# A change to a kernel

A Trainium2 kernel in raw Bass. Each change is traced through the code before it is run; then its result is given, and at the end why.

## The inputs

From the reference program:

~~~python
kernel_name = 'mk_dlrm_tower_d1_rec_r8_af98e5'
~~~

The reference program's inputs, by name, type and shape:

~~~text
dense_ctx: float32 [2048, 16]
ids: int32 [2048, 8]
tbl_0: float32 [1250, 1024]
tbl_1: float32 [1000, 1024]
tbl_2: float32 [1250, 1024]
tbl_3: float32 [1250, 1024]
tbl_4: float32 [1250, 1024]
tbl_5: float32 [1250, 1024]
tbl_6: float32 [1250, 1024]
tbl_7: float32 [12500, 1024]
W_top1: float32 [1040, 512]
b_top1: float32 [512]
W_top2: float32 [512, 256]
b_top2: float32 [256]
W_top3: float32 [256, 1]
L0_rec_Wn1: float32 [1024, 1024]
L0_rec_bn1: float32 [1024]
L0_rec_Wn2: float32 [1024, 1024]
L0_rec_bn2: float32 [1024]
L0_rec_Wa1: float32 [2048, 1024]
L0_rec_ba1: float32 [1024]
L0_rec_Wa2: float32 [1024, 1024]
L0_rec_ba2: float32 [1024]
L0_rec_Wo1: float32 [2048, 1024]
L0_rec_bo1: float32 [1024]
L0_rec_Wo2: float32 [1024, 1024]
L0_rec_bo2: float32 [1024]
L0_rec_not_idx: int32 [2]
L0_rec_and_pairs: int32 [2, 2]
L0_rec_or_pairs: int32 [1, 2]
~~~

## The kernel

This version passes the check below. Parts that the changes do not touch are left out, as marked.

~~~python
from contextlib import ExitStack
import concourse.bass as bass
from concourse import mybir
F32 = mybir.dt.float32
F32R = mybir.dt.float32r
I32 = mybir.dt.int32
U32 = mybir.dt.uint32
ALU = mybir.AluOpType
ACT = mybir.ActivationFunctionType
AX = mybir.AxisListType
P = 128
H = 1024
KB = H // P
N1, N2 = 512, 256
M1, M2 = N1 // P, N2 // P
BATCH = 2048
FIELDS = 8
DENSE = 16
# ... lines 19 to 22 left out
COLS = 256
WIDE = 512
FIELD_ORDER = [4, 5, 2, 3, 0, 1]
PIECES = {f: -(-VOCAB[f] // COLS) for f in FIELD_ORDER}
FIRST_PIECE, _at = {}, 0
for _f in FIELD_ORDER:
    FIRST_PIECE[_f] = _at
# ... lines 30 to 33 left out
CHUNK = 512
CHUNKS = BATCH // CHUNK
TILES = CHUNK // P
SOURCES = 3
# ... lines 38 to 41 left out
NCOLS = COL_WT3 + M2
def repeat(engine, first, count, body, period=2):
    rounds = count // period
    done = 0
    if rounds >= 2:
        with engine.Fori(0, rounds) as r:
            for s in range(period):
                body(r, first + s)
        done = rounds * period
    for i in range(first + done, first + count):
        body(0, i)
class Segment:
    def __init__(self, kind, weights, source, piece, units, target, bias=None, func=None):
        self.kind = kind
        self.weights = weights
        self.source, self.piece = source, piece
        self.units, self.target, self.bias, self.func = units, target, bias, func
        self.pieces_per_unit = 2 if kind == "columns" else 1
        self.groups_per_unit = {"rows": 4, "columns": 8, "fold": 2}[kind]
    def place(self, unit, group, piece):
        self.unit0, self.group0, self.piece0 = unit, group, piece
        self.unit_end = unit + self.units
        self.group_end = group + self.units * self.groups_per_unit
# ... lines 65 to 80 stand in the diff
    expected = sb("expected", [P, n], F32)
    field_no = sb("field_no", [P, FIELDS], F32)
    differ = sb("differ", [P, n], F32)
    differ_any = sb("differ_any", [P, 1], F32)
    hits = sb("hits", [P, npair, FIELDS], F32)
    processed = sb("processed", [P, FIELDS], F32)
    count = sb("count", [P, 1], F32)
    count_all = sb("count_all", [P, 1], F32)
    picks_landed = ctx.enter_context(nc.semaphore("picks_landed"))
    step = ctx.enter_context(nc.semaphore("structure_step"))
    with nc.Block() as block:
        @block.sync
        def _(sp):
# ... lines 94 to 99 stand in the diff
                dve.memset(expected[:, i:i + 1], float(v)).then_inc(step, 1)
            for f in range(FIELDS):
                dve.memset(field_no[:, f:f + 1], float(f)).then_inc(step, 1)
            at = n + FIELDS
            dve.wait_ge(picks_landed, 48)
            dve.tensor_copy(picks[:], picks_i[:]).then_inc(step, 1)
            dve.wait_ge(step, at + 1)
# ... lines 107 to 110 left out
            dve.wait_ge(step, at + 2 + npair)
# ... lines 112 to 114 left out
            dve.wait_ge(step, at + 4 + npair)
            dve.tensor_copy(flag[:], differ_any[:]).then_inc(step, 1)
            dve.tensor_scalar(remaining[:], processed[:], -1.0, 1.0, ALU.mult, ALU.add).then_inc(step, 1)
            dve.wait_ge(step, at + 6 + npair)
            dve.tensor_reduce(count[:], remaining[:], AX.X, ALU.add).then_inc(step, 1)
            dve.wait_ge(step, at + 7 + npair)
            dve.tensor_scalar(count_all[:], count[:], float(PAIRS), None, ALU.add).then_inc(step, 1)
# ... lines 122 to 128 stand in the diff
        dram = lambda name, shape: nc.dram_tensor(name, shape, F32, kind="Internal").ap()
        hidden_t = dram("hidden_t", [2 * PIECES[2], P, KB, COLS])
        tanh_t = dram("tanh_t", [2 * PIECES[2], P, KB, COLS])
        half = {f: dram(f"half_{f}", [PIECES[f] * COLS, H]) for f in FIELD_ORDER}
        w_hi, w_lo = sb("w_hi", [P, KB, H], F32R), sb("w_lo", [P, KB, H], F32R)
        z_hi, z_lo = sb("z_hi", [P, KB, N1], F32R), sb("z_lo", [P, KB, N1], F32R)
# ... lines 135 to 143 stand in the diff
        out_ring = small[:, 0:4, :]
        top_ring = small[:, 0:3, :]
        wt2 = small[:, 3:5, :].rearrange("p a b -> p (a b)").rearrange("p (k n) -> p k n", k=M1)
        wt1_dense = small[:, 5, :]
        dense_t = small[:, 6, :]
        identity = sb("identity", [P, P])
        columns = sb("columns", [P, NCOLS])
        b2 = sb("b2", [P, KB])
        bias1 = sb("bias1", [P, M1])
        ids = sb("ids", [P, CHUNKS, TILES * FIELDS], I32)
        ids_now = sb("ids_now", [P, 2, TILES * FIELDS], I32)
        bank = [ctx.enter_context(nc.psum_tensor(f"bank{i}", [P, WIDE], F32)) for i in range(8)]
        x_src = t["x_pieces"]
        segments = [
# ... lines 158 to 169 left out
        for s in segments:
            u, g, q = s.place(u, g, q)
        UNITS, GROUPS, ALL_PIECES = u, g, q
        STORED_GROUPS = segments[7].group_end
        made_by = {id(hidden_t): segments[2], id(tanh_t): segments[3]}
        last_of = {s.weights: s for s in segments}
# ... lines 176 to 181 stand in the diff
            BIASED[i] = n
            if s.bias:
# ... lines 184 to 193 stand in the diff
        products = sem("products")
        bank_free = sem("bank_free")
        fold_rounded = sem("fold_rounded")
# ... lines 197 to 202 left out
        b2_step = sem("b2_step")
        b2_product = sem("b2_product")
        top_landed = sem("top_landed")
        dense_landed = sem("dense_landed")
        dense_used = sem("dense_used")
        ids_ready = sem("ids_ready")
        looked_up = [sem(f"looked_up{i}") for i in range(4)]
        slot_taken = sem("slot_taken")
        added = sem("added")
        first_added = sem("first_added")
        relued = sem("relued")
        summed = sem("summed")
        and_summed = sem("and_summed")
        turned = sem("turned")
        turned_hi = sem("turned_hi")
        turned_lo = sem("turned_lo")
        h1_done, h1_out = sem("h1_done"), sem("h1_out")
        h1_used = sem("h1_used")
        h2_done, h2_out = sem("h2_done"), sem("h2_out")
        y_done, y_out = sem("y_done"), sem("y_out")
        y_stored = sem("y_stored")
        y_free = sem("y_free")
# ... lines 225 to 232 stand in the diff
                def load_weights(w, blocks):
                    for b in blocks:
                        n = block0[w] + b
                        if n >= 3:
                            sp.wait_ge(w_split, n - 2)
                        sp.dma_start(w_raw[:, n % 3], t["w_blocks"][n]).then_inc(w_landed[n % 3], 16)
                def load_piece(s, r, k):
                    q = s.piece0 + k
                    if not (isinstance(r, int) and q < 2):
                        sp.wait_ge(x_split, r * 2 + (q - 1))
                    made = made_by.get(id(s.source))
                    if made is not None:
                        unit = (s.piece + k) // 2
                        for ring in range(4):
# ... lines 247 to 255 stand in the diff
                    if first_of[w] is s and w + 1 < len(BLOCKS):
                        load_weights(w + 1, range(0, 3))
                    repeat(sp, 2, s.pieces - 2, lambda r, k: load_piece(s, r, k))
                    if i + 1 < len(segments):
                        for k in range(2):
                            load_piece(segments[i + 1], 0, k)
                    if last_of[w] is s and w + 1 < len(BLOCKS):
                        load_weights(w + 1, range(3, BLOCKS[w + 1]))
# ... lines 264 to 277 stand in the diff
                pool.memset(identity[:], 0.0).then_inc(identity_ready, 1)
                pool.wait_ge(identity_ready, 1)
# ... lines 280 to 304 stand in the diff
                pool.wait_ge(consts_landed, 16 * 2)
                for ring in range(4):
                    pool.wait_ge(stored[ring], 16 * STORED_GROUPS // 4)
                def lookup(slot, c, tile, fields):
                    pool.sem_inc(slot_taken, 1)
                    for j, f in enumerate(fields):
# ... lines 311 to 316 left out
                        ).then_inc(looked_up[slot], 16)
                def chunk(r, c):
                    pool.tensor_copy(ids_now[:, c % 2, :], ids[:, r * 2 + c, :]).then_inc(ids_ready, 1)
                    pool.wait_ge(ids_ready, r * 2 + (c + 1))
                    base = PER_CHUNK * (c + 1)
                    turned_at = lambda source, tile: r * (2 * PER_CHUNK) + (base + source * TILES * 2 + 2 * (tile + 1))
                    for tile in range(TILES):
                        if tile % 2 == 0:
                            pool.wait_ge(turned, r * (2 * PER_CHUNK) + (base - PER_CHUNK + AND * TILES * 2 + 2 * (2 + tile // 2 + 1)))
                        else:
                            pool.wait_ge(and_summed, r * 8 + 4 * c + (2 + tile // 2 + 1))
                        lookup(tile, c, tile, (6, 7))
                    for tile in range(TILES):
                        pool.wait_ge(turned, turned_at(REMAINING, tile))
                        lookup(tile, c, tile, (4, 5))
                    for tile in range(TILES):
                        for second, fields in enumerate(((0, 1), (2, 3))):
                            slot = (2 * tile + second) % 4
                            if tile < 2:
                                pool.wait_ge(turned, turned_at(OR, slot))
                            elif second:
                                pool.wait_ge(and_summed, r * 8 + 4 * (c + 1) + (tile - 2 + 1))
                            else:
                                pool.wait_ge(turned, turned_at(AND, tile - 2))
                            lookup(slot, c, tile, fields)
                repeat(pool, 0, CHUNKS, chunk)
            @block.scalar
            def _(act):
# ... lines 345 to 350 left out
                def evacuate(s, i, r, k, j):
                    per = s.groups_per_unit
                    g = s.group0 + k * per + j
                    ring = g % 4
                    act.wait_ge(products, r * (2 * per) + (g + 1))
                    if not (isinstance(r, int) and g < 4):
                        act.wait_ge(stored[ring], r * (16 * 2 * per // 4) + 16 * (g // 4))
                    if s.kind == "columns":
                        func, col = s.func
                        act.activation(out_ring[:, ring, :], bank[ring][:], func,
                                       bias=columns[:, col + j:col + j + 1]).then_inc(bank_free, 1)
                        dst = s.target.rearrange("(u a) p m c -> u m p a c", a=2)[r * 2 + k, j]
                        src = out_ring[:, ring, :].rearrange("p (a c) -> p a c", a=2)
                    else:
                        act.activation(out_ring[:, ring, :], bank[ring][:], ACT.Copy).then_inc(bank_free, 1)
                        side, tile = j // 2, j % 2
                        dst = rows_of(s.target)[r * 4 + (2 * k + tile), :, side * WIDE:(side + 1) * WIDE]
                        src = out_ring[:, ring, :]
                    if s.bias:
                        act.wait_ge(biased, r * (2 * per) + (BIASED[i] + k * per + j + 1))
# ... lines 371 to 376 stand in the diff
                    act.activation(w_hi[:, 2 * k + j, s.target * N1:(s.target + 1) * N1], bank[g % 4][:],
# ... lines 378 to 383 stand in the diff
                            for j in range(2):
                                fold(s, 0, k, j)
                        continue
                    if i == first_and:
                        act.wait_ge(biased, BIASED[i])
# ... lines 389 to 435 stand in the diff
                dve.sem_inc(turned_lo, 2)
                def split(s, r, k):
                    u = s.unit0 + k
                    buffer = u % 2
                    if not (isinstance(r, int) and u < 2):
                        per = s.groups_per_unit
                        if k >= 2:
                            dve.wait_ge(products, r * (2 * per) + (s.group0 + (k - 1) * per))
                        else:
                            before = segments[segments.index(s) - 1]
                            dve.wait_ge(products, before.group_end - (1 - k) * before.groups_per_unit)
                    for a in range(s.pieces_per_unit):
                        q = s.piece0 + k * s.pieces_per_unit + a
                        step = 2 * s.pieces_per_unit
                        cols = slice(a * COLS, (a + 1) * COLS)
                        dve.wait_ge(x_landed[q % 2], r * (16 * step // 2) + 16 * (q // 2 + 1))
                        dve.tensor_copy(x_hi[:, buffer, :, cols], x_raw[:, q % 2]).then_inc(x_rounded, 1)
                        dve.wait_ge(x_rounded, r * step + (q + 1))
                        dve.tensor_tensor(x_lo[:, buffer, :, cols], x_raw[:, q % 2], x_hi[:, buffer, :, cols],
                                          ALU.subtract).then_inc(x_split, 1)
# ... lines 456 to 463 left out
                def fold_lo(s, k):
                    for j in range(2):
                        g = s.group0 + k * 2 + j
                        cols = slice(s.target * N1, (s.target + 1) * N1)
                        dve.wait_ge(fold_rounded, g - segments[8].group0 + 1)
                        dve.tensor_tensor(w_lo[:, 2 * k + j, cols], bank[g % 4][:], w_hi[:, 2 * k + j, cols],
# ... lines 470 to 475 stand in the diff
                    def own(r, k):
                        if s.bias:
                            add_bias(s, i, r, k)
                        elif s.kind == "fold":
# ... lines 480 to 492 left out
                dve.scalar_tensor_tensor(out=b2[:], in0=columns[:, COL_BA2:COL_BA2 + KB], scalar=float(len(ANDS) // 2),
                                         in1=columns[:, COL_BO2:COL_BO2 + KB], op0=ALU.mult, op1=ALU.add).then_inc(b2_step, 1)
                dve.wait_ge(b2_step, 1)
                dve.tensor_copy(b2_parts[:, :, 0], b2[:]).then_inc(b2_step, 1)
                dve.wait_ge(b2_step, 2)
                dve.tensor_tensor(b2_parts[:, :, 1], b2[:], b2_parts[:, :, 0], ALU.subtract).then_inc(b2_step, 1)
                dve.wait_ge(b2_product, 1)
                dve.tensor_reduce(bias1[:], bank[7][:, 0:2 * M1].rearrange("p (m two) -> p m two", two=2),
# ... lines 501 to 515 stand in the diff
                            op.then_inc(summed, 1)
                        elif n == 0:
# ... lines 518 to 547 stand in the diff
                pe.sem_inc(dense_used, 1)
                def three_passes(out, stationary, moving, start, stop):
# ... lines 550 to 553 left out
                def unit(s, r, k):
                    per = s.groups_per_unit
                    buffer = (s.unit0 + k) % 2
                    pe.wait_ge(x_split, r * (2 * s.pieces_per_unit) + (s.piece0 + (k + 1) * s.pieces_per_unit))
                    for j in range(per):
                        g = s.group0 + k * per + j
                        pe.wait_ge(bank_free, r * (2 * per) + (g + 1))
                        if s.kind == "columns":
                            pe.wait_ge(w_split, block0[s.weights] + j + 1)
                        elif j == 0:
                            pe.wait_ge(w_split, block0[s.weights] + (KB // 2 if s.kind == "rows" else M1))
                        elif j == 2:
                            pe.wait_ge(w_split, block0[s.weights] + KB)
                        for kb in range(KB):
                            if s.kind == "columns":
                                cols = slice(j * P, (j + 1) * P)
                                stationary = w_hi[:, kb, cols], w_lo[:, kb, cols]
                                moving = x_hi[:, buffer, kb, :], x_lo[:, buffer, kb, :]
                            else:
                                side, tile = (j // 2, j % 2) if s.kind == "rows" else (0, j)
                                rows = slice(tile * P, (tile + 1) * P)
                                cols = slice(side * WIDE, (side + 1) * WIDE)
                                stationary = x_hi[:, buffer, kb, rows], x_lo[:, buffer, kb, rows]
                                moving = (w_hi[:, kb, cols], w_lo[:, kb, cols]) if s.kind == "rows" else (z_hi[:, kb, :], z_lo[:, kb, :])
                            last = three_passes(bank[g % 4][:], stationary, moving, kb == 0, kb == KB - 1)
                        last.then_inc(products, 1)
                for s in segments:
                    repeat(pe, 0, s.units, lambda r, k: unit(s, r, k))
                pe.wait_ge(b2_step, 3)
                for m in range(M1):
                    for kb in range(KB):
                        for part, z in enumerate((z_hi, z_lo)):
                            last = pe.matmul(bank[7][:, 2 * m:2 * m + 2], z[:, kb, m * P:(m + 1) * P], b2_parts[:, kb, :],
                                             start=(kb == 0 and part == 0), stop=(kb == KB - 1 and part == 1))
                last.then_inc(b2_product, 1)
                pe.wait_ge(bank_free, 4 + GROUPS)
# ... lines 590 to 620 stand in the diff
                            op.then_inc(dense_used, 1)
                    for kb in range(KB):
                        last = three_passes(bank[m][:], (hi[:, kb, cols], lo[:, kb, cols]),
                                            (x_hi[:, cb, kb, :], x_lo[:, cb, kb, :]), False,
# ... lines 625 to 654 stand in the diff
    def plain(w):
        return [w[r:min(r + P, w.shape[0]), :] for r in range(0, w.shape[0], P)]
    not_layers = [("not1", blocked(2), H), ("not2", blocked(3), H)]
    layers = (not_layers * len(NOTS)
              + [("and", blocked(4) + blocked(5), H)] * (len(ANDS) // 2)
              + [("or", blocked(0) + blocked(1), H)] * (len(ORS) // 2)
# ... lines 661 to 665 left out
    WRING = 3
# ... lines 667 to 672 left out
    with ExitStack() as ctx:
        sb = lambda name, shape, dt=F32: ctx.enter_context(nc.sbuf_tensor(name, shape, dt))
        sem = lambda name: ctx.enter_context(nc.semaphore(name))
# ... lines 676 to 680 left out
        weights = sb("weights", [P, WRING, H])
# ... lines 682 to 684 left out
        bias = {name: sb("row_" + name, [P, t[name].shape[0]]) for name in ("bn1", "bn2", "ba1", "bo1", "ba2", "bo2", "b_top1", "b_top2")}
# ... lines 686 to 688 left out
        turned_ps = ctx.enter_context(nc.psum_tensor("turned_ps", [P, 2 * KB * P], F32))
        out_ps = ctx.enter_context(nc.psum_tensor("out_ps", [P, H], F32))
# ... lines 691 to 706 left out
        y_tiles = t["y_rows"].rearrange("(n p) o -> n p o", p=P)
        dense_tiles = t["dense_ctx"].rearrange("(n p) d -> n p d", p=P)
# ... lines 709 to 714 stand in the diff
                with sp.Fori(0, NTILES) as i:
                    sp.wait_ge(tile_done, i + 1)
                    sp.dma_start(dense_sb[:], dense_tiles[i]).then_inc(dense_rows, 16)
                    n = 0
                    for _, blocks, width in layers:
                        for w in blocks:
# ... lines 721 to 723 left out
                            sp.wait_ge(w_used, i * WBLOCKS + (n + 1))
                            sp.dma_start(dst, w).then_inc(g_w_landed[n % WRING], 16)
                            n += 1
                sp.wait_ge(g_y_stored, 16 * NTILES)
            @block.gpsimd
            def _(pool):
# ... lines 730 to 733 left out
                pool.wait_ge(g_consts, 16 * (len(bias) + 1))
# ... lines 735 to 745 left out
            def _(act):
# ... lines 747 to 788 left out
            def _(dve):
# ... lines 790 to 792 left out
                with dve.Fori(0, NTILES) as i:
# ... lines 794 to 865 left out
                            dve.wait_ge(g_y_stored, i * 16 + 16)
                    dve.sem_inc(tile_done, 1)
# ... lines 868 to 880 stand in the diff
    full[:table.shape[0]] = table
    return full.reshape(n, COLS, KB, P).transpose(0, 3, 2, 1)
def _blocks(np, w):
    return w.reshape(KB, P, w.shape[1] // P, P).transpose(2, 1, 0, 3)
# ... lines 885 to 916 left out
    y = nc.dram_tensor("y_out", (BATCH, 1), F32, kind="ExternalOutput").ap()
# ... lines 918 to 922 left out
~~~

## The check

Each version is built for the chip and then run in the instruction-level simulator with its race detector on. The run must end, and the outputs must be finite and agree with the reference within bounds. A version can fail by a data race, a semaphore race, a deadlock, NaN or inf, wrong values, a read of memory that it has not written, or a refusal by the build. The simulator fills memory that was never written with NaN and refuses most reads of bytes that still belong to an earlier tile.

## Change 1, to the kernel above

~~~diff
--- before.py
+++ after.py
@@ -65,16 +65,33 @@
         self.pieces = self.units * self.pieces_per_unit
         self.piece_end = piece + self.pieces
         return self.unit_end, self.group_end, self.piece_end
-def read_structure(nc, ctx, not_idx, and_pairs, or_pairs):
+class FirstLoads:
+    def __init__(self, nc, ctx, t):
+        sem = lambda name: ctx.enter_context(nc.semaphore(name))
+        self.stage = ctx.enter_context(nc.sbuf_tensor("stage", [P, 4 * 2 * H], F32))
+        self.x_raw = self.stage[:, 0:2 * KB * COLS].rearrange("p (s k c) -> p s k c", s=2, k=KB)
+        self.w_raw = self.stage[:, 2 * KB * COLS:2 * KB * COLS + 3 * H].rearrange("p (s k c) -> p s k c", s=3, k=KB)
+        self.x_landed = [sem(f"x_landed{i}") for i in range(2)]
+        self.w_landed = [sem(f"w_landed{i}") for i in range(3)]
+        self.x_src, self.w_src = t["x_pieces"], t["w_blocks"]
+    def start(self, sp):
+        for k in range(3):
+            sp.dma_start(self.w_raw[:, k], self.w_src[k]).then_inc(self.w_landed[k], 16)
+            if k < 2:
+                sp.dma_start(self.x_raw[:, k], self.x_src[FIRST_PIECE[FIELD_ORDER[0]] + k]).then_inc(self.x_landed[k], 16)
+    def wait(self, sp):
+        for landed in self.x_landed + self.w_landed:
+            sp.wait_ge(landed, 16)
+def read_structure(nc, ctx, not_idx, and_pairs, or_pairs, first_loads):
     keep = lambda name, shape, dt: ctx.enter_context(nc.sbuf_tensor(name, shape, dt))
     flag = keep("flag", [P, 1], I32)
     picks_i = keep("picks_i", [P, len(STRUCTURE)], I32)
     remaining = keep("remaining", [P, FIELDS], F32)
     inv_count = keep("inv_count", [P, 1], F32)
     with ExitStack() as inner:
-        _read_structure(nc, inner, not_idx, and_pairs, or_pairs, picks_i, flag, remaining, inv_count)
+        _read_structure(nc, inner, not_idx, and_pairs, or_pairs, picks_i, flag, remaining, inv_count, first_loads)
     return picks_i, flag, remaining, inv_count
-def _read_structure(nc, ctx, not_idx, and_pairs, or_pairs, picks_i, flag, remaining, inv_count):
+def _read_structure(nc, ctx, not_idx, and_pairs, or_pairs, picks_i, flag, remaining, inv_count, first_loads):
     sb = lambda name, shape, dt: ctx.enter_context(nc.sbuf_tensor(name, shape, dt))
     n, npair = len(STRUCTURE), len(ANDS) + len(ORS)
     picks = sb("picks", [P, n], F32)
@@ -94,6 +111,7 @@
             sp.dma_start(picks_i[:, 0:2], not_idx.partition_broadcast(P)).then_inc(picks_landed, 16)
             sp.dma_start(picks_i[:, 2:6], and_pairs.rearrange("a b -> (a b)").partition_broadcast(P)).then_inc(picks_landed, 16)
             sp.dma_start(picks_i[:, 6:8], or_pairs.rearrange("a b -> (a b)").partition_broadcast(P)).then_inc(picks_landed, 16)
+            first_loads.start(sp)
         @block.vector
         def _(dve):
             for i, v in enumerate(STRUCTURE):
@@ -122,7 +140,7 @@
             dve.wait_ge(step, at + 8 + npair)
             dve.reciprocal(inv_count[:], count_all[:]).then_inc(step, 1)
             dve.wait_ge(step, at + 9 + npair)
-def table_path(nc, inv_count, t):
+def table_path(nc, inv_count, first_loads, t):
     with ExitStack() as ctx:
         sb = lambda name, shape, dt=F32: ctx.enter_context(nc.sbuf_tensor(name, shape, dt))
         sem = lambda name: ctx.enter_context(nc.semaphore(name))
@@ -135,9 +153,7 @@
         x_hi = sb("x_hi", [P, 2, KB, WIDE], F32R)
         x_lo = sb("x_lo", [P, 2, KB, WIDE], F32R)
         b2_parts = sb("b2_parts", [P, KB, 2], F32R)
-        stage = sb("stage", [P, 4 * 2 * H])
-        x_raw = stage[:, 0:2 * KB * COLS].rearrange("p (s k c) -> p s k c", s=2, k=KB)
-        w_raw = stage[:, 2 * KB * COLS:2 * KB * COLS + 3 * H].rearrange("p (s k c) -> p s k c", s=3, k=KB)
+        stage, x_raw, w_raw = first_loads.stage, first_loads.x_raw, first_loads.w_raw
         bias_row = stage[:, 7 * H:8 * H]
         looked = stage[:, :].rearrange("p (s two n) -> p s two n", s=4, two=2)
         small = sb("small", [P, 7, WIDE])
@@ -176,6 +192,7 @@
         first_of = {s.weights: s for s in reversed(segments)}
         BLOCKS = [KB] * 6 + [M1]
         block0 = [sum(BLOCKS[:i]) for i in range(len(BLOCKS) + 1)]
+        TOP = len(BLOCKS) - 1
         BIASED = {}
         n = 0
         for i, s in enumerate(segments):
@@ -184,10 +201,9 @@
                 n += s.units * s.groups_per_unit
         BIASED_ALL = n
         first_and = [s.bias for s in segments].index("ba1")
-        x_landed = [sem(f"x_landed{i}") for i in range(2)]
+        x_landed, w_landed = first_loads.x_landed, first_loads.w_landed
         x_rounded = sem("x_rounded")
         x_split = sem("x_split")
-        w_landed = [sem(f"w_landed{i}") for i in range(3)]
         w_scaled = sem("w_scaled")
         w_rounded = sem("w_rounded")
         w_split = sem("w_split")
@@ -225,8 +241,33 @@
         C_UNIT = UNITS % 2
         PER_CHUNK = SOURCES * TILES * 2
         REMAINING, OR, AND = range(SOURCES)
+        batch_steps = [("turn", 0, REMAINING, tile) for tile in range(TILES)]
+        for c in range(CHUNKS):
+            for source in range(SOURCES):
+                for m in range(M1):
+                    batch_steps.append(("multiply", c, source, m))
+                    if source < AND:
+                        batch_steps.append(("turn", c, source + 1, m))
+                    elif c + 1 < CHUNKS:
+                        batch_steps.append(("turn", c + 1, REMAINING, m))
+                    if source == AND and m:
+                        batch_steps.append(("top2", c, m - 1))
+                    if source == REMAINING and c and m == 0:
+                        batch_steps.append(("top2", c - 1, M1 - 1))
+                    if source == REMAINING and c and m == 2:
+                        batch_steps.append(("top3", c - 1))
+        batch_steps += [("top2", CHUNKS - 1, M1 - 1), ("top3", CHUNKS - 1)]
+        turns = [tuple(at) for name, *at in batch_steps if name == "turn"]
+        next_turn = dict(zip(turns, turns[1:]))
         def rows_of(dst):
             return dst.rearrange("(n p) c -> n p c", p=P)
+        def weight_parts(w, b):
+            hi, lo = (z_hi, z_lo) if w == TOP else (w_hi, w_lo)
+            cols = slice(b * P, (b + 1) * P)
+            return w_raw[:, (block0[w] + b) % 3], hi[:, :, cols], lo[:, :, cols]
+        def weights_lo(engine, w, b):
+            raw, hi, lo = weight_parts(w, b)
+            engine.tensor_tensor(lo, raw, hi, ALU.subtract).then_inc(w_split, 1)
         with nc.Block() as block:
             @block.sync
             def _(sp):
@@ -247,9 +288,6 @@
                             sp.wait_ge(stored[ring], r * (16 * 2) + 16 * (made.group0 + 8 * (unit + 1)) // 4)
                     sp.dma_start(x_raw[:, q % 2], s.source[r * 2 + (s.piece + k)]).then_inc(x_landed[q % 2], 16)
                 sp.sem_inc(y_free, 1)
-                load_weights(0, range(0, 3))
-                for k in range(2):
-                    load_piece(segments[0], 0, k)
                 load_weights(0, range(3, BLOCKS[0]))
                 for i, s in enumerate(segments):
                     w = s.weights
@@ -264,14 +302,17 @@
                 sp.wait_ge(stored[3], 16 * STORED_GROUPS // 4)
                 sp.dma_start(wt2, t["wt2"]).then_inc(top_landed, 16)
                 sp.dma_start(wt1_dense[0:DENSE, :], t["W_top1"][H:H + DENSE, :]).then_inc(top_landed, 16)
-                def chunk(r, c):
-                    sp.wait_ge(dense_used, r * 2 + (c + 1))
-                    sp.dma_start(dense_t[0:DENSE, :], t["dense_t"][r * 2 + c]).then_inc(dense_landed, 16)
-                    sp.wait_ge(y_out, r * 2 + (c + 1))
-                    sp.dma_start(t["y"][r * 2 + c], top_ring[0:1, 0, :]).then_inc(y_stored, 16)
-                    sp.wait_ge(y_stored, r * 32 + 16 * (c + 1))
+                def load_dense(c):
+                    sp.wait_ge(dense_used, c + 1)
+                    sp.dma_start(dense_t[0:DENSE, :], t["dense_t"][c]).then_inc(dense_landed, 16)
+                load_dense(0)
+                for c in range(CHUNKS):
+                    if c + 1 < CHUNKS:
+                        load_dense(c + 1)
+                    sp.wait_ge(y_out, c + 1)
+                    sp.dma_start(t["y"][c], top_ring[0:1, 0, :]).then_inc(y_stored, 16)
+                    sp.wait_ge(y_stored, 16 * (c + 1))
                     sp.sem_inc(y_free, 1)
-                repeat(sp, 0, CHUNKS, chunk)
                 sp.wait_ge(y_stored, 16 * CHUNKS)
             @block.gpsimd
             def _(pool):
@@ -280,25 +321,14 @@
                 pool.affine_select(out=identity[:], in_=identity[:], compare_op=ALU.not_equal, fill=1.0,
                                    base=0, pattern=[[-1, P]], channel_multiplier=1).then_inc(identity_ready, 1)
                 for w, blocks in enumerate(BLOCKS):
-                    top = w == len(BLOCKS) - 1
-                    hi, lo = (z_hi, z_lo) if top else (w_hi, w_lo)
-                    for b in range(blocks):
+                    for b in range(blocks if w else 0):
                         n = block0[w] + b
-                        raw = w_raw[:, n % 3]
-                        cols = slice(b * P, (b + 1) * P)
-                        pool.wait_ge(w_landed[n % 3], 16 * (n // 3 + 1))
-                        if top:
-                            pool.tensor_scalar(raw, raw, inv_count[:, 0:1], None, ALU.mult).then_inc(w_scaled, 1)
-                            pool.wait_ge(w_scaled, b + 1)
-                        elif w:
-                            before = last_of[w - 1]
-                            if before.kind == "columns":
-                                pool.wait_ge(products, before.group_end - KB + b + 1)
-                            else:
-                                pool.wait_ge(products, before.group_end - (2 if b < KB // 2 else 0))
-                        pool.tensor_copy(hi[:, :, cols], raw).then_inc(w_rounded, 1)
+                        if w == TOP:
+                            pool.wait_ge(w_landed[n % 3], 16 * (n // 3 + 1))
+                            pool.tensor_scalar(w_raw[:, n % 3], w_raw[:, n % 3], inv_count[:, 0:1], None,
+                                               ALU.mult).then_inc(w_scaled, 1)
                         pool.wait_ge(w_rounded, n + 1)
-                        pool.tensor_tensor(lo[:, :, cols], raw, hi[:, :, cols], ALU.subtract).then_inc(w_split, 1)
+                        weights_lo(pool, w, b)
                 pool.wait_ge(w_split, block0[-1])
                 pool.wait_ge(x_split, ALL_PIECES)
                 pool.wait_ge(biased, BIASED_ALL)
@@ -371,6 +401,25 @@
                     else:
                         act.wait_ge(bank_free, r * (2 * per) + (4 + g + 1))
                     act.dma_start(dst, src).then_inc(stored[ring], 16)
+                def weights_hi(w, b):
+                    n = block0[w] + b
+                    raw, hi, _ = weight_parts(w, b)
+                    if w == TOP:
+                        act.wait_ge(w_scaled, b + 1)
+                    else:
+                        act.wait_ge(w_landed[n % 3], 16 * (n // 3 + 1))
+                    act.activation(hi, raw, ACT.Copy).then_inc(w_rounded, 1)
+                def next_weights(s, j):
+                    w = s.weights + 1
+                    if s.kind == "columns":
+                        blocks = [j]
+                    elif j % 2 == 0:
+                        blocks = []
+                    else:
+                        blocks = range((j // 2) * KB // 2, (j // 2 + 1) * KB // 2)
+                    for b in blocks:
+                        if b < BLOCKS[w]:
+                            weights_hi(w, b)
                 def fold(s, r, k, j):
                     g = s.group0 + k * 2 + j
                     act.wait_ge(products, r * 4 + (g + 1))
@@ -378,6 +427,8 @@
                                    ACT.Copy).then_inc(fold_rounded, 1)
                     act.wait_ge(fold_split, g - segments[8].group0 + 1)
                     act.sem_inc(bank_free, 1)
+                for b in range(BLOCKS[0]):
+                    weights_hi(0, b)
                 for i, s in enumerate(segments):
                     if s.kind == "fold":
                         for k in range(s.units):
@@ -389,47 +440,58 @@
                         act.dma_start(bias_row, t["ba1"].partition_broadcast(P)).then_inc(bias_landed, 16)
                     per = s.groups_per_unit
                     unit = lambda r, k: [evacuate(s, i, r, k, j) for j in range(per)]
-                    if i == 0:
+                    last = s is last_of[s.weights]
+                    first = 1 if i == 0 else 0
+                    if first:
                         unit(0, 0)
-                        repeat(act, 1, s.units - 1, unit)
-                    else:
-                        repeat(act, 0, s.units, unit)
+                    repeat(act, first, s.units - last - first, unit)
+                    if last:
+                        for j in range(per):
+                            evacuate(s, i, 0, s.units - 1, j)
+                            next_weights(s, j)
                 for ring in range(4):
                     act.wait_ge(stored[ring], 16 * STORED_GROUPS // 4)
-                def turn_hi(r, c, source, tile):
+                def turn_hi(c, source, tile):
                     func = ACT.Relu if source == OR else ACT.Copy
                     cb = (C_UNIT + SOURCES * c + source) % 2
                     for h in range(2):
                         n = PER_CHUNK * c + (source * TILES + tile) * 2 + h
-                        act.wait_ge(turned, r * (2 * PER_CHUNK) + (PER_CHUNK + n + 1))
+                        act.wait_ge(turned, PER_CHUNK + n + 1)
                         act.activation(x_hi[:, cb, 4 * h:4 * h + 4, tile * P:(tile + 1) * P],
                                        bank[4 + h][:].rearrange("p (b c) -> p b c", b=4), func).then_inc(turned_hi, 1)
-                def relu_second(r, c, tile):
+                def relu_second(c, tile):
                     slot = (2 * tile + 1) % 4
-                    act.wait_ge(added, r * 8 + 4 * c + (tile + 1))
+                    act.wait_ge(added, 4 * c + tile + 1)
                     act.activation(looked[:, slot, 0, :], looked[:, slot, 0, :], ACT.Relu).then_inc(relued, 1)
-                def chunk(r, c):
-                    order = [(source, tile) for source in range(SOURCES) for tile in range(TILES)]
-                    for n, (source, tile) in enumerate(order):
-                        if n + 1 < len(order) and order[n + 1][0] == AND:
-                            relu_second(r, c, order[n + 1][1])
-                        turn_hi(r, c, source, tile)
-                    for m in range(M1):
-                        act.wait_ge(h1_done, r * (2 * M1) + (M1 * c + m + 1))
-                        if m == 0:
-                            act.wait_ge(y_free, r * 2 + (c + 1))
-                            act.wait_ge(b2_step, 4)
-                        if m == 3:
-                            act.wait_ge(h1_used, r * 2 + (c + 1))
-                        act.activation(top_ring[:, m % 3, :], bank[m][:], ACT.Relu,
-                                       bias=bias1[:, m:m + 1]).then_inc(h1_out, 1)
+                def h1_block(c, m):
+                    act.wait_ge(h1_done, M1 * c + m + 1)
+                    if m == 0:
+                        act.wait_ge(b2_step, 5)
+                        act.wait_ge(y_free, c + 1)
+                    if m == 3:
+                        act.wait_ge(h1_used, c + 1)
+                    act.activation(top_ring[:, m % 3, :], bank[m][:], ACT.Relu,
+                                   bias=bias1[:, m:m + 1]).then_inc(h1_out, 1)
+                def h2_blocks(c):
                     for m in range(M2):
-                        act.wait_ge(h2_done, r * (2 * M2) + (M2 * c + m + 1))
+                        act.wait_ge(h2_done, M2 * c + m + 1)
                         act.activation(top_ring[:, 1 + m, :], bank[6 + m][:], ACT.Relu,
                                        bias=columns[:, COL_BT2 + m:COL_BT2 + m + 1]).then_inc(h2_out, 1)
-                    act.wait_ge(y_done, r * 2 + (c + 1))
+                def y_row(c):
+                    act.wait_ge(y_done, c + 1)
                     act.activation(top_ring[0:1, 0, :], bank[6][0:1, :], ACT.Copy).then_inc(y_out, 1)
-                repeat(act, 0, CHUNKS, chunk)
+                for name, *at in batch_steps:
+                    if name == "turn":
+                        following = next_turn.get(tuple(at))
+                        if following and following[1] == AND:
+                            relu_second(following[0], following[2])
+                        turn_hi(*at)
+                    elif name == "multiply" and at[1] == AND:
+                        h1_block(at[0], at[2])
+                    elif name == "top2" and at[1] == M1 - 1:
+                        h2_blocks(at[0])
+                    elif name == "top3":
+                        y_row(at[0])
             @block.vector
             def _(dve):
                 dve.sem_inc(and_summed, 4)
@@ -470,6 +532,9 @@
                                           ALU.subtract).then_inc(fold_split, 1)
                 for k in range(2):
                     split(segments[0], 0, k)
+                    for b in range(k * KB // 2, (k + 1) * KB // 2):
+                        dve.wait_ge(w_rounded, b + 1)
+                        weights_lo(dve, 0, b)
                 for i, s in enumerate(segments):
                     if s.bias:
                         dve.wait_ge(bias_landed, 16 if s.bias == "bo1" else 32)
@@ -501,15 +566,15 @@
                                   AX.X, ALU.add).then_inc(b2_step, 1)
                 dve.wait_ge(b2_step, 4)
                 dve.tensor_tensor(bias1[:], bias1[:], columns[:, COL_BT1:COL_BT1 + M1], ALU.add).then_inc(b2_step, 1)
-                def add_rows(r, c, source, tile):
+                def add_rows(c, source, tile):
                     if source != AND:
                         slots = [tile]
-                        uses = [c * 4 + source]
+                        use = c * 4 + source
                     else:
                         slots = [(2 * tile + 1) % 4, (2 * tile) % 4]
-                        uses = [c * 4 + 2 + tile // 2] * 2
+                        use = c * 4 + 2 + tile // 2
                     for n, slot in enumerate(slots):
-                        dve.wait_ge(looked_up[slot], r * (32 * 8) + 32 * (uses[n] + 1))
+                        dve.wait_ge(looked_up[slot], 32 * (use + 1))
                         a, b = looked[:, slot, 0, :], looked[:, slot, 1, :]
                         op = dve.tensor_tensor(a, a, b, ALU.add)
                         if source != AND:
@@ -518,30 +583,29 @@
                             op.then_inc(added, 1)
                         else:
                             op.then_inc(first_added, 1)
-                            dve.wait_ge(first_added, r * 8 + 4 * c + (tile + 1))
-                            dve.wait_ge(relued, r * 8 + 4 * c + (tile + 1))
+                            dve.wait_ge(first_added, 4 * c + tile + 1)
+                            dve.wait_ge(relued, 4 * c + tile + 1)
                             dve.scalar_tensor_tensor(out=a, in0=a, scalar=0.0, in1=looked[:, slots[0], 0, :],
                                                      op0=ALU.max, op1=ALU.add).then_inc(and_summed, 1)
-                def turn_lo(r, c, source, tile):
+                def turn_lo(c, source, tile):
                     cb = (C_UNIT + SOURCES * c + source) % 2
                     for h in range(2):
                         n = PER_CHUNK * c + (source * TILES + tile) * 2 + h
                         where = (slice(None), cb, slice(4 * h, 4 * h + 4), slice(tile * P, (tile + 1) * P))
                         turned_bank = bank[4 + h][:].rearrange("p (b c) -> p b c", b=4)
-                        dve.wait_ge(turned_hi, r * (2 * PER_CHUNK) + (n + 1))
+                        dve.wait_ge(turned_hi, n + 1)
                         if source == OR:
                             dve.scalar_tensor_tensor(out=x_lo[where], in0=turned_bank, scalar=0.0, in1=x_hi[where],
                                                      op0=ALU.max, op1=ALU.subtract).then_inc(turned_lo, 1)
                         else:
                             dve.tensor_tensor(x_lo[where], turned_bank, x_hi[where], ALU.subtract).then_inc(turned_lo, 1)
-                def chunk(r, c):
-                    order = [(source, tile) for source in range(SOURCES) for tile in range(TILES)]
-                    add_rows(r, c, *order[0])
-                    for n, at in enumerate(order):
-                        if n + 1 < len(order):
-                            add_rows(r, c, *order[n + 1])
-                        turn_lo(r, c, *at)
-                repeat(dve, 0, CHUNKS, chunk)
+                add_rows(0, REMAINING, 0)
+                for name, *at in batch_steps:
+                    if name == "turn":
+                        following = next_turn.get(tuple(at))
+                        if following:
+                            add_rows(*following)
+                        turn_lo(*at)
             @block.tensor
             def _(pe):
                 pe.sem_inc(turned, PER_CHUNK)
@@ -590,31 +654,31 @@
                 pe.wait_ge(identity_ready, 2)
                 pe.wait_ge(top_landed, 32)
                 pe.wait_ge(b2_step, 4)
-                def turn(r, c, source, tile):
+                def turn(c, source, tile):
                     if source == AND:
-                        pe.wait_ge(and_summed, r * 8 + 4 * c + (4 + tile + 1))
+                        pe.wait_ge(and_summed, 4 * c + 4 + tile + 1)
                         slot = (2 * tile) % 4
                     else:
-                        pe.wait_ge(summed, r * (2 * 2 * TILES) + (c * 2 * TILES + source * TILES + tile + 1))
+                        pe.wait_ge(summed, c * 2 * TILES + source * TILES + tile + 1)
                         slot = tile
                     for h in range(2):
                         n = PER_CHUNK * c + (source * TILES + tile) * 2 + h
-                        pe.wait_ge(turned_lo, r * (2 * PER_CHUNK) + (n + 1))
+                        pe.wait_ge(turned_lo, n + 1)
                         for b in range(4):
                             kb = 4 * h + b
                             last = pe.transpose(bank[4 + h][:, b * P:(b + 1) * P],
                                                 looked[:, slot, 0, kb * P:(kb + 1) * P], identity[:])
                         last.then_inc(turned, 1)
-                def multiply(r, c, source, m):
+                def multiply(c, source, m):
                     cb = (C_UNIT + SOURCES * c + source) % 2
                     hi, lo, at = [(z_hi, z_lo, 0), (w_hi, w_lo, N1), (w_hi, w_lo, 0)][source]
                     cols = slice(at + m * P, at + (m + 1) * P)
                     if m == 0:
-                        pe.wait_ge(turned_lo, r * (2 * PER_CHUNK) + (2 + PER_CHUNK * c + (source + 1) * TILES * 2))
+                        pe.wait_ge(turned_lo, 2 + PER_CHUNK * c + (source + 1) * TILES * 2)
                     if source == REMAINING:
-                        pe.wait_ge(h1_out, r * (2 * M1) + (M1 * c + m + 1))
+                        pe.wait_ge(h1_out, M1 * c + m + 1)
                         if m == 0:
-                            pe.wait_ge(dense_landed, r * 32 + 16 * (c + 1))
+                            pe.wait_ge(dense_landed, 16 * (c + 1))
                         op = pe.matmul(bank[m][:], wt1_dense[0:DENSE, m * P:(m + 1) * P], dense_t[0:DENSE, :],
                                        start=True, stop=False)
                         if m == M1 - 1:
@@ -625,30 +689,27 @@
                                             source == AND and kb == KB - 1)
                     if source == AND:
                         last.then_inc(h1_done, 1)
-                def chunk(r, c):
-                    for tile in range(TILES):
-                        turn(r, c, REMAINING, tile)
-                    for source in range(SOURCES):
-                        for m in range(M1):
-                            multiply(r, c, source, m)
-                            if source + 1 < SOURCES:
-                                turn(r, c, source + 1, m)
-                    for kb in range(M1):
-                        pe.wait_ge(h1_out, r * (2 * M1) + (4 + M1 * c + kb + 1))
-                        for m in range(M2):
-                            last = pe.matmul(bank[6 + m][:], wt2[:, kb, m * P:(m + 1) * P], top_ring[:, kb % 3, :],
-                                             start=(kb == 0), stop=(kb == M1 - 1))
-                            if kb == M1 - 1:
-                                last.then_inc(h2_done, 1)
-                            elif kb == 0 and m == M2 - 1:
-                                last.then_inc(h1_used, 1)
+                def top2(c, kb):
+                    pe.wait_ge(h1_out, 4 + M1 * c + kb + 1)
+                    if kb == 0 and c:
+                        pe.wait_ge(y_out, c)
                     for m in range(M2):
-                        pe.wait_ge(h2_out, r * (2 * M2) + (M2 * c + m + 1))
+                        last = pe.matmul(bank[6 + m][:], wt2[:, kb, m * P:(m + 1) * P], top_ring[:, kb % 3, :],
+                                         start=(kb == 0), stop=(kb == M1 - 1))
+                        if kb == M1 - 1:
+                            last.then_inc(h2_done, 1)
+                        elif kb == 0 and m == M2 - 1:
+                            last.then_inc(h1_used, 1)
+                def top3(c):
+                    for m in range(M2):
+                        pe.wait_ge(h2_out, M2 * c + m + 1)
                         last = pe.matmul(bank[6][0:1, :], columns[:, COL_WT3 + m:COL_WT3 + m + 1], top_ring[:, 1 + m, :],
                                          start=(m == 0), stop=(m == M2 - 1))
                     last.then_inc(y_done, 1)
-                repeat(pe, 0, CHUNKS, chunk)
-def general_path(nc, picks_i, remaining, inv_count, t):
+                do = {"turn": turn, "multiply": multiply, "top2": top2, "top3": top3}
+                for name, *at in batch_steps:
+                    do[name](*at)
+def general_path(nc, picks_i, remaining, inv_count, first_loads, t):
     def blocked(first):
         w = t["w_blocks"][first * KB:(first + 1) * KB].rearrange("b p k c -> k p b c")
         return [w[kb] for kb in range(KB)]
@@ -709,6 +770,7 @@
         with nc.Block() as block:
             @block.sync
             def _(sp):
+                first_loads.wait(sp)
                 for name, tile in bias.items():
                     sp.dma_start(tile[:], t[name].partition_broadcast(P)).then_inc(g_consts, 16)
                 sp.dma_start(g_ids[:], t["ids"].rearrange("p c (n f) -> p (c n) f", f=FIELDS)).then_inc(g_consts, 16)
@@ -868,13 +930,14 @@
                     assert steps[0] == DVE_STEPS, steps[0]
 def build(nc, t):
     with ExitStack() as ctx:
-        picks_i, flag, remaining, inv_count = read_structure(nc, ctx, t["not_idx"], t["and_pairs"], t["or_pairs"])
+        first_loads = FirstLoads(nc, ctx, t)
+        picks_i, flag, remaining, inv_count = read_structure(nc, ctx, t["not_idx"], t["and_pairs"], t["or_pairs"], first_loads)
         other = nc.values_load(flag[0:1, 0:1], min_val=0, max_val=1,
                                skip_runtime_bounds_check_because="a comparison's result is 0 or 1")
         with nc.If(other == 0):
-            table_path(nc, inv_count, t)
+            table_path(nc, inv_count, first_loads, t)
         with nc.Else():
-            general_path(nc, picks_i, remaining, inv_count, t)
+            general_path(nc, picks_i, remaining, inv_count, first_loads, t)
 def _pieces(np, table):
     n = -(-table.shape[0] // COLS)
     full = np.zeros((n * COLS, H), table.dtype)
~~~

### Trace

1. Hunks in order.
 - `FirstLoads` owns `stage` (8192 fp32, 32 KiB per partition), `x_raw`, `w_raw`, `x_landed`, `w_landed`. The first three weight blocks and two x pieces are issued in the structure block.
 - `table_path` takes these names over; `TOP = 6`, `batch_steps`, `next_turn`, `weight_parts` and `weights_lo` are new.
 - SP: initial loads removed, batch loop unrolled with `load_dense` one chunk ahead.
 - Pool: keeps `w_lo` for w >= 1 and the TOP scaling. ACT: takes `w_hi` through `weights_hi` and `next_weights`. DVE: takes `w_lo` for w = 0.
 - Batch phase: ACT, DVE and PE unrolled over `batch_steps`; bias wait becomes `b2_step` 5; `top2` waits on `y_out`.
 - `general_path`: SP waits for the early loads.

2. Early loads. Each of the five DMAs has its own semaphore reaching 16. DVE later waits `x_landed[q % 2]` at `16 * (q // 2 + 1)` = 16 for q = 0, 1; ACT waits `w_landed[n % 3]` at 16 for n = 0, 1, 2. `load_weights(0, range(3, 8))` continues with n = 3, and `load_piece` continues at k = 2. `stage` and these semaphores sit in the outer context, entered before the inner stack, so freed structure buffers do not overlap them. In the other branch `first_loads.wait(sp)` covers all five. Segment 0's definition is left out, so its source piece is not printed; `FIRST_PIECE[4]` is 0. General-path space cannot be totalled from the printed lines.

3. Weight 0 start. ACT runs `weights_hi(0, b)` for b = 0..7; SP's load of n = 3 waits `w_split` 1. DVE runs split of unit 0, then `wait_ge(w_rounded, b + 1)` and `weights_lo(dve, 0, b)` for b = 0..3, then unit 1 and b = 4..7. Does this stall? Segment 0's rows units need one piece each, and both are already loading. Block 0 is rounded, DVE raises `w_split` to 1, and n = 3 loads. The slot of n - 3 is reused only after its `lo`, which followed its `hi`. This closes.

4. Two engines raise `w_split`. Can Pool's ninth increment mix with DVE's eight? Pool waits `w_rounded` >= 9, raised by `weights_hi(1, 0)` after an `evacuate` of weight 0's last unit. At j = 1 that has waited for product g + 1, side 0. The last trip to check is side 1: PE waits `w_split` 8 only at j == 2, so at j = 1 of the last unit this unit alone proves 4. The earlier units ran j = 2 with the wait for `block0 + KB` = 8, and PE issues in order. Segment 0 spans more than one unit, since the DVE prologue splits units 0 and 1. The increments are ordered.

5. Overwriting `w_hi`/`w_lo`. Columns: group j reads columns j * P; `evacuate` j waits `products` for that group and then block j is rewritten. Rows: j = 1 frees columns 0..511 and writes `range(0, 4)`; j = 3 frees the rest and writes `range(4, 8)`. Matmuls start and complete in order per the Trainium skill's TensorE page, so group j = 1 done implies j = 0 done. Pool's `lo` follows `w_rounded`, hence the same product. At TOP, j = 1 writes blocks 0..3 and j = 3 is cut by `b < BLOCKS[w]`. The segment table is left out, but fold groups wait for `block0[s.weights] + M1` and take the `continue`, avoiding next weights.

6. Does ACT, now holding both evacuation and rounding, close a cycle? In a columns last unit, j = 0, 1, 2 need blocks loaded at the weight's first segment. Block 3 is loaded by SP after the next segment's pieces 0 and 1. Those need `x_split` up to `piece_end`, already met because PE is multiplying this unit. They may also need `stored` of a made unit: segment 3 reading `hidden_t` asks for `unit = (s.piece + k) // 2`. At piece 0 that is unit 0, stored before the last unit if segment 2 has two or more units. `2 * PIECES[2]` pieces at two per unit give `PIECES[2]` units; a one-unit segment would stick here. `VOCAB` and the table are left out. Nothing printed makes it one.

7. Same question for biased rows: ACT waits `biased` before going on. DVE's bias add needs no weights, and the first next unit's pieces precede `load_weights` on SP. The exact DVE interleaving is left out; the product wait `before.group_end - (1 - k) * groups_per_unit` fits split 0 before the last unit and split 1 after it. For TOP, Pool scales 48, ACT rounds it, Pool reaches `w_split` 49, SP loads 51, Pool scales it: no cycle.

8. Operands: `weights_hi` is an ACT copy SBUF to SBUF, [P, 8, 128] to a F32R slice, the output dtype of `fold`. The DVE subtract has both SBUF inputs starting at partition 0. Both are legal.

9. Batch order: PE does turn REMAINING 0..3; then multiply(0,REM,m) with turn OR m, OR with AND, AND with the next chunk's REMAINING. The x buffer for chunk c+1 REMAINING has parity 3c+3, that of OR (3c+1), whose multiplies precede it on PE; AND uses 3c+2. Banks 4 and 5 remain gated by `turned_lo` >= n + 1 with the initial 2.

10. Lookup loop, c = 1: Pool needs `turned` 24 + 22 = 46 for slot 0, which is chunk 0 AND tile 2. DVE calls `add_rows(1, REM, 0)` before `turn_lo(0, AND, 3)`; that lookup needs only tile 2. Slot 2 needs 48, tile 3, reached by PE before DVE needs `add_rows(1, REM, 2)`. Slots 1 and 3 need `and_summed` 7 and 8. No cycle.

11. `top_ring`: h1 goes to slots 0, 1, 2, 0; m = 3 waits `h1_used`, given by `top2(c, 0)`, which PE issues after multiply(c,AND,1). `h2_blocks` overwrites slots 1 and 2 after `h2_done`, past kb = 1 and 2. `y_row` writes slot 0 after `y_done`. The next `h1_block(c+1, 0)` waits `y_free` c + 2, after the store. Slots 1 and 2 are free since `top3(c)` preceded `y_row(c)`.

12. Banks 6 and 7: does `top2(c, 0)` with `start` clobber y in bank 6? `pe.wait_ge(y_out, c)` covers chunk c - 1's read. `top3` writes bank 6 after `h2_out` 2c + 1, so ACT has read it; ACT may then read bank 7, another bank. Banks 0..3 are restarted after `h1_out` 4c + m + 1.

13. SP: c = 0 issues dense 1 after `dense_used` 2 (multiply(0,REM,3)), then waits y 1, which needs multiply(1,REM,2) and dense 1: landed in time. c = 1 waits `dense_used` 3, which follows `top3(0)`, whose y is already sent. c = 3 skips the load. `b2_step`: stt, copy, subtract, reduce, add give 5, so ACT's wait of 5 covers the final `bias1`.

14. ACT, DVE and PE walk one list. At (OR,3), ACT's `relu_second` waits `added`, raised by DVE's `add_rows(AND,0)` before its own `turn_lo`; DVE then waits `relued`. This closes.

15. Nothing fails in the printed lines. The riskiest new access is ACT rewriting `w_hi` during the last unit, closed by `act.wait_ge(products, r * (2 * per) + (g + 1))` in `evacuate`. What remains is unseen general-path space and segment sizes. The forecast is a pass.

Verdict before the run: it passes the check (chance of passing: 83 in 100).

### Result

The version passed the check.

## Why change 1 passed

A near version deadlocked:

~~~text
DeadlockException: Deadlock detected!
simulate(): machine quiescent with 62 timeline(s) still parked — deadlock:
  core 0 I-10524: parked on SemWait { wait: SyncWait { sync_type: semaphore, id: 149, ant_name: Some("y_out"), wait_mode: sem_ge_reg, wait_value: None, wait_reg: Some("SP_tmp_428") }, receive_overhead_ns: 0 }
  core 0 I-2441: parked on SemWait { wait: SyncWait { sync_type: semaphore, id: 140, ant_name: Some("turned"), wait_mode: sem_ge_imm, wait_value: Some(57), wait_reg: None }, receive_overhead_ns: 8 }
[cut]
~~~

From that version to this one:

~~~diff
--- before.py
+++ after.py
@@ -303,12 +303,15 @@
                 sp.dma_start(wt2, t["wt2"]).then_inc(top_landed, 16)
                 sp.dma_start(wt1_dense[0:DENSE, :], t["W_top1"][H:H + DENSE, :]).then_inc(top_landed, 16)
-                def chunk(r, c):
-                    sp.wait_ge(dense_used, r * 2 + (c + 1))
-                    sp.dma_start(dense_t[0:DENSE, :], t["dense_t"][r * 2 + c]).then_inc(dense_landed, 16)
-                    sp.wait_ge(y_out, r * 2 + (c + 1))
-                    sp.dma_start(t["y"][r * 2 + c], top_ring[0:1, 0, :]).then_inc(y_stored, 16)
-                    sp.wait_ge(y_stored, r * 32 + 16 * (c + 1))
+                def load_dense(c):
+                    sp.wait_ge(dense_used, c + 1)
+                    sp.dma_start(dense_t[0:DENSE, :], t["dense_t"][c]).then_inc(dense_landed, 16)
+                load_dense(0)
+                for c in range(CHUNKS):
+                    if c + 1 < CHUNKS:
+                        load_dense(c + 1)
+                    sp.wait_ge(y_out, c + 1)
+                    sp.dma_start(t["y"][c], top_ring[0:1, 0, :]).then_inc(y_stored, 16)
+                    sp.wait_ge(y_stored, 16 * (c + 1))
                     sp.sem_inc(y_free, 1)
-                repeat(sp, 0, CHUNKS, chunk)
                 sp.wait_ge(y_stored, 16 * CHUNKS)
             @block.gpsimd
~~~

The easiest place to break is the new skew between chunks. In `batch_steps`, `("multiply", 1, REMAINING, 0)` comes before `("top2", 0, 3)`, and `("top3", 0)` follows `("multiply", 1, REMAINING, 2)`. PE therefore waits at `pe.wait_ge(dense_landed, 16 * (c + 1))` for 32 before it can finish y of chunk 0. SP must load dense 1 before it waits for that y. It does: `load_dense(c + 1)` stands ahead of `sp.wait_ge(y_out, c + 1)`, and its own wait, `dense_used` 2, is met by multiply(0, REMAINING, 3).

The near version kept one `chunk` body, with `sp.wait_ge(y_out, r * 2 + (c + 1))` before the next chunk's dense load. SP waited for y 0, PE for dense 1. The message shows a wait on `y_out` with an SP register. It also shows `turned` at 57, which is `PER_CHUNK + n + 1` with n = 32: chunk 1, OR, tile 0, h 0. That is likely ACT's wait in `turn_hi`. PE issues that turn just after multiply(1, REMAINING, 0), so PE stuck there fits, although its own wait is in the cut part. The rule comes from the code: each engine meets its waits in program order, and these two waits closed a cycle.

The single `dense_t` buffer stays safe, because each reload waits for the previous chunk's last dense matmul.

The trace in hindsight. The forecast was right. Step 13 decided it: dense 1 is issued after `dense_used` 2 and before the wait for y, while that y needs multiply(1, REMAINING, 2). The near run confirms that dependency, though the step did not name the cycle the old order would make. Steps 3, 4 and 6 rest partly on the left-out segment table: that segment 0 is of kind rows, that segment 3 reads `hidden_t`, and that no segment has a single unit. Step 12 needs the initial `h1_out` count and step 7 the DVE interleaving, both left out. The passing run settles in the simulator the doubt about a one-unit stall and the doubt about general-path space in the build; how the chip behaves is not run.

To carry over. When a software skew lets PE start the next chunk before finishing the last one's output, check that the loading queue issues the next chunk's input before it waits for the previous chunk's result, and that the single buffer is free by then.
